# A change to a kernel

A Trainium2 kernel in Tile for eight cores. Each change is traced through the code before it is run; then its result is given, and at the end why.

## The inputs

From the reference program:

~~~python
kernel_name = 'mk_vit_tower_cls_d1_tok_img2048_r4_435e9f'
~~~

The reference program's inputs, by name, type and shape, before any split over the cores:

~~~text
x: bfloat16 [8, 256, 64, 2]
cls_tok: bfloat16 [1, 1, 512]
L0_tok_log_dt: bfloat16 [256]
L0_tok_B_ri: bfloat16 [256, 64, 2]
L0_tok_inv_A_real: bfloat16 [256, 64]
L0_tok_A_imag: bfloat16 [256, 64]
L0_attn_Wq: bfloat16 [512, 512]
L0_attn_bq: bfloat16 [512]
L0_attn_Wk: bfloat16 [512, 512]
L0_attn_bk: bfloat16 [512]
L0_attn_Wv: bfloat16 [512, 512]
L0_attn_bv: bfloat16 [512]
L0_attn_Wo: bfloat16 [512, 512]
L0_attn_bo: bfloat16 [512]
L0_attn_spiral_weight: bfloat16 [16]
L0_attn_helix_rotation: bfloat16 [512]
L0_ffn_router_w: bfloat16 [512, 8]
L0_ffn_router_b: bfloat16 [8]
L0_ffn_expert_w: bfloat16 [8, 512, 512]
L0_ffn_expert_b: bfloat16 [8, 512]
L0_ffn_out_w: bfloat16 [512, 512]
L0_ffn_out_b: bfloat16 [512]
~~~

## The kernel

This version passes the check below. Parts that the changes do not touch are left out, as marked.

~~~python
import contextlib
import numpy as np
import ml_dtypes
from concourse import bass, mybir
from concourse.kernels.custom_comms.mesh import (
    tile_mesh_allgather_device,
    tile_mesh_alltoall_device,
)
AF = mybir.ActivationFunctionType
ALU = mybir.AluOpType
AX = mybir.AxisListType
BF = mybir.dt.bfloat16
# ... lines 13 to 15 left out
PI = float(np.pi)
# ... lines 17 to 24 left out
def _consts():
    ident = np.eye(128, dtype=np.float32)
    p = np.arange(128)
    mask_a = np.zeros((128, 4, 128), np.float32)
    mask_b = np.zeros((128, 4, 128), np.float32)
    for j in range(4):
        mask_a[p, j, 32 * (p // 32) + j] = 1.0
        mask_b[:, j, :] = mask_a[:, j, :].T
    return np.concatenate(
        [ident, mask_a.reshape(128, 512), mask_b.reshape(128, 512)], axis=1
    ).astype(ml_dtypes.bfloat16)
def kernel(tc, ins, outs):
    nc = tc.nc
    out = outs[0]
    V, S, G, T, SY = nc.vector, nc.scalar, nc.gpsimd, nc.tensor, nc.sync
    ET = mybir.EngineType
    const_dram = nc.inline_tensor(_consts(), name="kconst")
    with contextlib.ExitStack() as st:
# ... lines 43 to 59 stand in the diff
            return T.matmul(o, lhsT=l, rhs=r, start=start, stop=stop, **kw)
        S.preload_act_table_set("natural_log_exp_and_others")
        par = sb.tile([32, 257], BF, name="par")
        xin = sb.tile([128, 2, 128], BF, name="xin")
        cst = sb.tile([128, 1152], BF, name="cst")
        vec = sb.tile([64, 128], BF, name="vec")
        SY.dma_start(out=par[:, 0:64], in_=ins["L0_tok_inv_A_real"][:, :])
        SY.dma_start(
            out=par[:, 256:257],
            in_=ins["L0_tok_log_dt"][:].rearrange("(h o) -> h o", o=1),
        )
        SY.dma_start(out=cst[:, 0:128], in_=const_dram[:, 0:128])
        SY.dma_start(out=par[:, 64:128], in_=ins["L0_tok_A_imag"][:, :])
        SY.dma_start(
            out=par[:, 128:256],
            in_=ins["L0_tok_B_ri"][:, :, :].rearrange("h n r -> h (n r)"),
        )
        xrows = ins["x"][:, :, :, :].rearrange("c h n r -> (c h) (n r)")
# ... lines 78 to 142 stand in the diff
        tabs = [sb.tile([128, 2, 16, 8], F32, name=f"tab{t}") for t in range(3)]
        for t in range(2):
            V.memset(tabs[t][:, 0, :, 0:1], 1.0)
            V.memset(tabs[t][:, 1, :, 0:1], 0.0)
        ones = sb.tile([128, 128], BF, name="ones")
        V.memset(ones[:, :], 1.0)
        mean_w = sb.tile([128, 128], BF, name="mean_w")
        V.memset(mean_w[:, :], 1.0 / 512)
        nms = [sb.tile([128, 2, 128], BF, name=f"nm{j}") for j in range(4)]
# ... lines 152 to 155 left out
        ptp = mm_tile([128, 5, 16], name="ptp")
        cols = [
            par[:, 0:64],
            par[:, 256:257].to_broadcast([32, 64]),
# ... lines 160 to 163 left out
        for f, ap in enumerate(cols):
            for hp in range(2):
                mm(
                    ptp[64 * hp : 64 * hp + 64, f, :],
                    ap,
                    ident[0:32, 16 * hp : 16 * hp + 16],
# ... lines 170 to 172 left out
        ctp = mm_tile([128, 2, 16, 8], name="ctp")
        for ri in range(2):
            for t in range(2):
                for hp in range(2):
                    mm(
                        ctp[64 * hp : 64 * hp + 64, ri, :, 4 * t : 4 * t + 4].rearrange(
                            "p h c -> p c h"
                        ),
                        xin[:, t, ri::2],
                        ident.rearrange("p (c h) -> p c h", c=4)[
                            :, :, 16 * hp : 16 * hp + 16
                        ],
                        True,
                        True,
# ... lines 187 to 193 stand in the diff
                    T.transpose(
                        tp[:, k2, ko * 128 : ko * 128 + 128],
                        wn[nm][:, ko, ki * 128 : ki * 128 + 128],
                        ident,
                    )
            S.copy(wT[nm][:, 2 * half : 2 * half + 2, :], tp[:, :, :])
        e2 = sb.tile([128, 2, 16], F32, name="e2")
        S.activation(e2[:, :, :], ptp[:, 0:2, :], AF.Exp)
        cb16 = sb.tile([128, 2, 16, 8, 2], BF, name="cb16")
        for ri in range(2):
            S.mul(
                cb16[:, ri, :, :, :].rearrange("p h c d -> p (h c) d"),
                ctp[:, ri, :, :]
                .rearrange("p h c -> p (h c)")
                .unsqueeze(2)
                .to_broadcast([128, 128, 2]),
                1.0 if ri == 0 else -1.0,
            )
        dt = e2[:, 1, :]
        py = sb.tile([128, 2, 16], F32, name="py")
        at = sb.tile([128, 16], F32, name="at")
        V.tensor_tensor(at[:, :], e2[:, 0, :], dt, ALU.mult)
        V.tensor_tensor(py[:, 1, :], ptp[:, 2, :], dt, ALU.mult)
        V.tensor_scalar(py[:, 0, :], at[:, :], 2.0, None, ALU.add)
        sq = sb.tile([128, 2, 16], F32, name="sq")
        V.tensor_tensor(sq[:, :, :], py[:, :, :], py[:, :, :], ALU.mult)
        den = sb.tile([128, 16], F32, name="den")
        V.tensor_tensor(den[:, :], sq[:, 0, :], sq[:, 1, :], ALU.add)
        inv = sb.tile([128, 16], F32, name="inv")
        V.reciprocal(inv[:, :], den[:, :])
        g2 = sb.tile([128, 2, 16], F32, name="g2")
        V.tensor_tensor(
            g2[:, :, :],
            py[:, :, :],
            inv[:, :].unsqueeze(1).to_broadcast([128, 2, 16]),
            ALU.mult,
        )
        pw = [sb.tile([128, 2, 16], F32, name=f"pw{k}") for k in range(9)]
        V.tensor_scalar(pw[0][:, 0, :], g2[:, 0, :], 4.0, -1.0, ALU.mult, ALU.add)
        V.tensor_scalar(pw[0][:, 1, :], g2[:, 1, :], 4.0, None, ALU.mult)
        def square_ops(k):
            q2 = wk.tile([128, 2, 16], F32, name="q2")
            yield V.tensor_tensor(q2[:, :, :], pw[k][:, :, :], pw[k][:, :, :], ALU.mult)
            yield V.scalar_tensor_tensor(
                pw[k + 1][:, 1, :], pw[k][:, 0, :], 2.0, pw[k][:, 1, :], ALU.mult, ALU.mult
            )
            yield V.tensor_tensor(
                pw[k + 1][:, 0, :], q2[:, 0, :], q2[:, 1, :], ALU.subtract
            )
        def cmul_ops(eng, tab, k, w, pfx):
            shp = [128, 2, 16, k]
            ta = wk.tile([128, 2, 16, 4], F32, name=pfx + "ta")
            tb = wk.tile([128, 2, 16, 4], F32, name=pfx + "tb")
            wr = w[:, 0, :].unsqueeze(1).unsqueeze(3).to_broadcast(shp)
            wi = w[:, 1, :].unsqueeze(1).unsqueeze(3).to_broadcast(shp)
            yield eng.tensor_tensor(ta[:, :, :, 0:k], tab[:, :, :, 0:k], wr, ALU.mult)
            yield eng.tensor_tensor(tb[:, :, :, 0:k], tab[:, :, :, 0:k], wi, ALU.mult)
            yield eng.tensor_tensor(
                tab[:, 0, :, k : 2 * k], ta[:, 0, :, 0:k], tb[:, 1, :, 0:k], ALU.subtract
            )
            yield eng.tensor_tensor(
                tab[:, 1, :, k : 2 * k], ta[:, 1, :, 0:k], tb[:, 0, :, 0:k], ALU.add
            )
        def e_ops():
            gd = sb.tile([128, 2, 16], F32, name="gd")
            yield V.scalar_tensor_tensor(
# ... lines 260 to 262 left out
                dt.unsqueeze(1).to_broadcast([128, 2, 16]),
                ALU.mult,
                ALU.mult,
            )
            be = sb.tile([128, 2, 2, 16], F32, name="be")
            for b in range(2):
                yield V.tensor_tensor(
                    be[:, b, :, :],
                    ptp[:, 3:5, :],
                    gd[:, b, :].unsqueeze(1).to_broadcast([128, 2, 16]),
                    ALU.mult,
                )
            yield V.tensor_tensor(
                tabs[2][:, 0, :, 0], be[:, 0, 0, :], be[:, 1, 1, :], ALU.subtract
            )
            yield V.tensor_tensor(
                tabs[2][:, 1, :, 0], be[:, 0, 1, :], be[:, 1, 0, :], ALU.add
# ... lines 280 to 288 left out
        def run(*gens):
            for g in gens:
                for _ in g:
# ... lines 292 to 295 left out
        def tab_ops(eng, t, k, pfx):
            return cmul_ops(eng, tabs[t], 1 << k, pw[3 * t + k][:, :, :], pfx)
        weave(chain(square_ops(0), square_ops(1), square_ops(2)), e_ops())
        run(tab_ops(G, 0, 0, "g"), tab_ops(G, 0, 1, "g"), tab_ops(G, 0, 2, "g"))
        tb16 = sb.tile([128, 2, 16, 8], BF, name="tb16")
        G.tensor_copy(tb16[:, :, :, :], tabs[0][:, :, :, :])
        weave(
            chain(square_ops(3), square_ops(4), square_ops(5), square_ops(6), square_ops(7)),
            chain(tab_ops(V, 1, 0, "v"), tab_ops(V, 1, 1, "v"), tab_ops(V, 1, 2, "v")),
        )
        run(tab_ops(V, 2, 0, "v"), tab_ops(V, 2, 1, "v"), tab_ops(V, 2, 2, "v"))
        ub16 = sb.tile([128, 2, 16, 8, 2], BF, name="ub16")
# ... lines 308 to 314 stand in the diff
            .rearrange("p r h c -> p (r h c)")
# ... lines 316 to 328 stand in the diff
        def pln(tile, ri):
            return (
                tile[:, ri, :, :]
                .rearrange("p h (a b) -> p h a b", b=2)
                .unsqueeze(2)
                .to_broadcast(SHP)
            )
        def prod(eng, a, ra, b, rb_, name):
            t = sb.tile(SHP, BF, name=name)
            eng.tensor_tensor(t[:], dup(a, ra), pln(b, rb_), ALU.mult)
            return t
        l_ii = prod(G, ub16, 1, tb16, 1, "l_ii")
        r_ir = prod(G, cb16, 1, vb16, 0, "r_ir")
        l_ri = prod(V, ub16, 0, tb16, 1, "l_ri")
        l_ir = prod(V, ub16, 1, tb16, 0, "l_ir")
# ... lines 344 to 377 stand in the diff
        recv = sb.tile([128, 8, 4, 32], BF, name="recv")
# ... lines 379 to 418 stand in the diff
            def like(ap):
                if len(shape) == 3:
                    return ap.rearrange("p (a b) -> p a b", b=shape[2])
                return ap
            mp = mm_tile([128, 512], name="lnm")
            vp = mm_tile([128, 512], name="lnv")
            mpv = mp[:, 0:n]
            vpv = vp[:, 0:n]
            for j in range(4):
                if j % 2 == 0:
                    V.tensor_tensor(like(sqt[:, j, :]), xs[j], xs[j], ALU.mult)
                else:
                    S.activation(like(sqt[:, j, :]), xs[j], AF.Square)
            for j in range(4):
                mm(like(mpv), mean_w[:, :], xs[j], j == 0, j == 3)
            for j in (0, 2, 1, 3):
                mm(vpv, mean_w[:, :], sqt[:, j, :], j == 0, j == 3)
            xc = sb.tile([128, 4, n + n % 2], BF, name=pfx + "xc", tag="lnxc")
            msq = sb.tile([128, n], F32, name=pfx + "msq", tag="lnmsq")
            S.activation(msq[:, :], mpv, AF.Square)
            var = sb.tile([128, n], F32, name=pfx + "var", tag="lnvar")
            V.tensor_tensor(like(xc[:, 0, 0:n]), xs[0], like(mpv), ALU.subtract)
            V.tensor_tensor(var[:, :], vpv, msq[:, :], ALU.subtract)
            V.tensor_scalar(var[:, :], var[:, :], 0.0, None, ALU.max)
            lnv = sb.tile([128, n], F32, name=pfx + "lnv", tag="lnlnv")
            S.activation(lnv[:, :], var[:, :], AF.Ln, bias=eps[:, :])
            rstd = sb.tile([128, n + n % 2], BF, name=pfx + "rstd", tag="lnrstd")
            S.activation(rstd[:, 0:n], lnv[:, :], AF.Exp, scale=-0.5)
            for j in range(1, 4):
                V.tensor_tensor(like(xc[:, j, 0:n]), xs[j], like(mpv), ALU.subtract)
            for j in range(4):
                V.tensor_tensor(dst[j], xc[:, j, 0:n], rstd[:, 0:n], ALU.mult)
        xn = sb.tile([128, 4, 258], BF, name="xn")
        layernorm(
            [clsb[:, j : j + 1] for j in range(4)],
            1,
# ... lines 455 to 460 stand in the diff
        for m in range(4):
            for j in range(4):
                mm(
                    bop[:, m : m + 1],
                    wT["Wo"][:, j, m * 128 : m * 128 + 128],
                    bvb[:, j : j + 1],
                    j == 0,
# ... lines 468 to 474 stand in the diff
            [xn[:, j, 0:256] for j in range(4)],
            "a",
        )
        qT = sb.tile([128, 4, 258], BF, name="qT")
        kT = sb.tile([128, 4, 258], BF, name="kT")
        qblk = sb.tile([128, 4, 128], BF, name="qblk")
        kblk = sb.tile([128, 4, 128], BF, name="kblk")
        def proj_qk(m):
            qp = mm_tile([128, 257], name="qp")
            for k in range(4):
                mm(
# ... lines 486 to 491 left out
            S.activation(
                qT[:, m, 0:257],
                qp[:, :],
                AF.Identity,
                scale=gq[:, m : m + 1],
                bias=bqg[:, m : m + 1],
            )
            kp = mm_tile([128, 257], name="kp")
            for k in range(4):
                mm(
                    kp[:, :],
                    wT["Wk"][:, k, m * 128 : m * 128 + 128],
                    xn[:, k, 0:257],
# ... lines 505 to 517 stand in the diff
            )
            G.tensor_scalar(
                qblk[:, m, :], mask_a[:, m, :], qT[:, m, 256:257], None, ALU.mult
            )
        vv = sb.tile([128, 2, 512], BF, name="vv")
        vblk = sb.tile([128, 4, 128], BF, name="vblk")
        def proj_v(t):
            vp = mm_tile([128, 512], name="vp")
            for k in range(4):
                mm(
                    vp[:, :],
                    xn[:, k, t * 128 : t * 128 + 128]
                    if t < 2
                    else xn[:, k, 256:257].to_broadcast([128, 128]),
                    wT["Wv"][:, k, :],
                    k == 0,
                    k == 3,
                )
            if t < 2:
                S.copy(vv[:, t, :], vp[:, :])
            else:
                vc = sb.tile([128, 4, 128], BF, name="vc")
                S.copy(vc[:].rearrange("p j d -> p (j d)"), vp[:, :])
                G.tensor_tensor(vblk[:, :, :], vc[:, :, :], mask_b, ALU.mult)
# ... lines 542 to 568 stand in the diff
                mm(
                    ck[:, t, :],
                    qT[:, j, t * 128 : t * 128 + 128],
                    kblk[:, j, j::32],
                    True,
                    True,
                )
            V.tensor_tensor(nms[j][:, :, j::32], cm[j][:, :, :], ck[:, :, :], ALU.max)
            tpp = mm_tile([128, 2, 128], BF, name="tpp")
            for t in range(2):
                T.transpose(tpp[:, t, :], nms[j][:, t, :], ident)
# ... lines 580 to 614 stand in the diff
            for j in range(4):
                mm(sqp[:, :], qblk[:, j, :], kT[:, j, 0:257], j == 0, j == 3)
            V.tensor_reduce(nqb[:, :], sqp[:, :], AX.X, ALU.max, negate=True)
            diag = sb.tile([128, 128], BF, name="diag")
            G.tensor_scalar(diag[:, :], ident, nqb[:, :], None, ALU.mult)
            scq = mm_tile([128, 2, 128], name="scq")
            for t in range(2):
                for j in range(4):
                    mm(
                        scq[:, t, :],
                        kT[:, j, t * 128 : t * 128 + 128],
                        qblk[:, j, :],
                        j == 0,
                        False,
                    )
                mm(scq[:, t, :], ones[:, :], diag[:, :], False, True)
            for t in range(2):
                S.activation(
                    pT[:, t, :, 256].rearrange("p (j i) -> p j i", i=4),
                    scq[:, t, :].rearrange("p (i r) -> p r i", i=4)[:, 0:4, :],
                    AF.Exp,
                )
        pTk = [sb.tile([128, 258], BF, name=f"pTk{g}") for g in range(2)]
        def cls_key(g):
            pkp = mm_tile([128, 257], name="pkp")
            for j2 in range(2):
                j = 2 * g + j2
                mm(pkp[:, :], kblk[:, j, :], qT[:, j, 0:257], j2 == 0, False)
            mm(pkp[:, 256:257], ident, nqb[:, :], False, False)
            for j2 in range(2):
                j = 2 * g + j2
                mm(pkp[:, 0:256], ident, nmt[j][:, 0:256], False, j2 == 1)
            S.activation(pTk[g][:, 0:257], pkp[:, :], AF.Exp)
        aT = sb.tile([128, 4, 258], BF, name="aT")
        def pv(j):
            op = mm_tile([128, 257], name="op")
            dp = mm_tile([128, 257], name="dp")
            for dst, first, den_ in ((dp, mask_b[:, j, :], True), (op, vblk[:, j, :], False)):
                mm(dst[:, :], first, pTk[j // 2][:, 0:257], True, True)
                for t in range(2):
                    for i in range(4):
                        h = 4 * j + i
                        mm(
                            dst[32 * i : 32 * i + 32, :],
                            ones[:, 0:32] if den_ else vv[:, t, 32 * h : 32 * h + 32],
                            pT[:, t, h, 0:257],
                            False,
                            t == 1,
# ... lines 663 to 709 stand in the diff
                ident,
                recv[:, :, m, :],
                True,
                False,
                skip_group_check=True,
            )
            mm(
                wp(m)[:, 256:257],
                ident,
                clsb[:, m : m + 1],
                False,
                False,
                skip_group_check=True,
            )
        for j in range(4):
            if j == 3:
                pv(3)
            for m in range(4):
                mm(
                    wp(m),
# ... lines 730 to 733 left out
                    skip_group_check=True,
                )
        for m in range(4):
            if m % 2 == 0:
                V.tensor_scalar(
                    h2[:, m, 0:257], wp(m), bo2[:, m : m + 1], None, ALU.add
                )
            else:
                S.activation(
                    h2[:, m, 0:257], wp(m), AF.Identity, bias=bo2[:, m : m + 1]
                )
        for m in range(4):
            G.tensor_scalar(
                h2b[:, m, 0:257], h2[:, m, 0:257], vt[:, 20 + m : 21 + m], None, ALU.add
            )
        x2 = sb.tile([128, 4, 258], BF, name="x2")
        layernorm(
            [h2[:, j, 0:257] for j in range(4)],
            257,
            [x2[:, j, 0:257] for j in range(4)],
# ... lines 754 to 760 stand in the diff
            mm(lp[:, t, :], ones[0:1, :], rb[:, :], True, False)
            for j in range(4):
                mm(
                    lp[:, t, :],
                    x2[:, j, starts[t] : starts[t] + 128],
                    rw[:, j, :],
# ... lines 767 to 813 stand in the diff
        lg = sb.tile([128, 3, 8], F32, name="lg")
        V.tensor_copy(lg[:, :, :], lp[:, :, :])
        m8 = sb.tile([128, 3, 8], F32, name="m8")
# ... lines 817 to 819 left out
        V.tensor_tensor(dl[:, :], m8[:, :, 0], m8[:, :, 1], ALU.subtract)
        th = sb.tile([128, 3], F32, name="th")
        S.activation(th[:, :], dl[:, :], AF.Tanh, scale=0.5)
        k1 = sb.tile([128, 3, 8], F32, name="k1")
        k2 = sb.tile([128, 3, 8], F32, name="k2")
        V.tensor_tensor(
            k1[:, :, :], lg[:, :, :], m8[:, :, 0:1].to_broadcast([128, 3, 8]), ALU.is_ge
        )
        V.tensor_tensor(
            k2[:, :, :], lg[:, :, :], m8[:, :, 1:2].to_broadcast([128, 3, 8]), ALU.is_ge
        )
        g_lo = sb.tile([128, 3], F32, name="g_lo")
        V.tensor_scalar(g_lo[:, :], th[:, :], -0.5, 0.5, ALU.mult, ALU.add)
        V.tensor_tensor(
            k1[:, :, :], k1[:, :, :], th[:, :].unsqueeze(2).to_broadcast([128, 3, 8]), ALU.mult
        )
        V.tensor_tensor(
            k1[:, :, :], k1[:, :, :], g_lo[:, :].unsqueeze(2).to_broadcast([128, 3, 8]), ALU.add
        )
        gt = sb.tile([128, 3, 8], BF, name="gt")
# ... lines 840 to 876 stand in the diff
                    h2b[:, m, t0 : t0 + n],
                    ident,
                    m == 0,
# ... lines 880 to 926 stand in the diff
~~~

## The check

Each version is built for the chip and then run in the instruction-level simulator with its race detector on. The run must end, and the outputs must be finite and agree with the reference within bounds. A version can fail by a data race, a semaphore race, a deadlock, NaN or inf, wrong values, a read of memory that it has not written, or a refusal by the build. The simulator fills memory that was never written with NaN and refuses most reads of bytes that still belong to an earlier tile. Tile gives a tile its slot at its first write; tiles of one tag take their slots in the order in which the code first writes them, while other ready work may be reordered; a deadlock over slots is found when the kernel is built.

## Change 1, to the kernel above

~~~diff
--- before.py
+++ after.py
@@ -43,17 +43,14 @@
         sb = st.enter_context(tc.tile_pool(name="sb", bufs=1))
         rot = st.enter_context(tc.tile_pool(name="rot", bufs=3))
         wk = st.enter_context(tc.tile_pool(name="wk", bufs=2))
-        ps = st.enter_context(
-            tc.tile_pool(name="ps", bufs=3, space=bass.MemoryType.PSUM)
-        )
         pm = st.enter_context(
-            tc.tile_pool(name="pm", bufs=2, space=bass.MemoryType.PSUM)
+            tc.tile_pool(name="pm", bufs=8, space=bass.MemoryType.PSUM)
         )
         st.enter_context(
-            tc.manual_schedule(engines={ET.PE, ET.DVE, ET.Activation, ET.Pool})
-        )
-        def sc_tile(shape, dt=F32, name="sc"):
-            return ps.tile(shape, dt, tag="sc", name=name)
+            tc.manual_schedule(
+                engines={ET.PE, ET.DVE, ET.Activation, ET.Pool, ET.SP}
+            )
+        )
         def mm_tile(shape, dt=F32, name="mm"):
             return pm.tile(shape, dt, tag="mm", name=name)
         def mm(o, l, r, start, stop, **kw):
@@ -78,65 +75,66 @@
         G.dma_start(
             out=xin[:, :, :], in_=xrows.rearrange("(t p) f -> p t f", p=128)
         )
-        names = [
-            "L0_attn_bq",
-            "L0_attn_bk",
-            "L0_attn_bv",
-            "L0_attn_bo",
-            "L0_attn_helix_rotation",
-            "L0_ffn_out_b",
-        ]
-        for i, nm in enumerate(names):
-            G.dma_start(
-                out=vec[4 * i : 4 * i + 4, :],
-                in_=ins[nm][:].rearrange("(j p) -> j p", p=128),
-            )
-        G.dma_start(
-            out=vec[24:28, :],
-            in_=ins["cls_tok"][:, :, :].rearrange("a b (j p) -> (a b j) p", p=128),
-        )
-        G.dma_start(
-            out=vec[28:60, :],
-            in_=ins["L0_ffn_expert_b"][:, :].rearrange("e (j p) -> (e j) p", p=128),
-        )
-        spir = sb.tile([4, 4], BF, name="spir")
-        G.dma_start(
-            out=spir[:, :],
-            in_=ins["L0_attn_spiral_weight"][:].rearrange("(j i) -> j i", i=4),
-        )
-        rb = sb.tile([1, 8], BF, name="rb")
-        G.dma_start(
-            out=rb[:, :],
-            in_=ins["L0_ffn_router_b"][:].rearrange("(o e) -> o e", o=1),
-        )
         WN = ("Wq", "Wk", "Wv", "Wo")
         wn = {}
         wn2 = [
             sb.tile([128, 2, 4, 512], BF, name=f"wn{i}", tag=f"wide{i}") for i in range(2)
         ]
-        for i, nm in enumerate(WN):
-            wn[nm] = wn2[i // 2][:, i % 2]
+        def load_w(i):
+            wn[WN[i]] = wn2[i // 2][:, i % 2]
             SY.dma_start(
-                out=wn[nm],
-                in_=ins["L0_attn_" + nm][:, :].rearrange("(k p) f -> p k f", p=128),
-            )
+                out=wn[WN[i]],
+                in_=ins["L0_attn_" + WN[i]][:, :].rearrange("(k p) f -> p k f", p=128),
+            )
+        load_w(0)
+        names = [
+            "L0_attn_helix_rotation",
+            "L0_attn_bq",
+            "L0_attn_bk",
+            "L0_attn_bv",
+            "L0_attn_bo",
+            "L0_ffn_out_b",
+        ]
+        for i, nm in enumerate(names):
+            SY.dma_start(
+                out=vec[4 * i : 4 * i + 4, :],
+                in_=ins[nm][:].rearrange("(j p) -> j p", p=128),
+            )
+        SY.dma_start(
+            out=vec[24:28, :],
+            in_=ins["cls_tok"][:, :, :].rearrange("a b (j p) -> (a b j) p", p=128),
+        )
+        SY.dma_start(
+            out=vec[28:60, :],
+            in_=ins["L0_ffn_expert_b"][:, :].rearrange("e (j p) -> (e j) p", p=128),
+        )
+        spir = sb.tile([4, 4], BF, name="spir")
+        SY.dma_start(
+            out=spir[:, :],
+            in_=ins["L0_attn_spiral_weight"][:].rearrange("(j i) -> j i", i=4),
+        )
+        load_w(1)
+        load_w(2)
+        load_w(3)
         SY.dma_start(out=cst[:, 128:], in_=const_dram[:, 128:])
+        rb = sb.tile([1, 8], BF, name="rb")
+        SY.dma_start(
+            out=rb[:, :],
+            in_=ins["L0_ffn_router_b"][:].rearrange("(o e) -> o e", o=1),
+        )
         rw = sb.tile([128, 4, 8], BF, name="rw")
         SY.dma_start(
             out=rw[:, :, :],
             in_=ins["L0_ffn_router_w"][:, :].rearrange("(k p) e -> p k e", p=128),
         )
-        ew = sb.tile([128, 8, 4, 512], BF, name="ew")
-        for e in range(8):
+        ew = [sb.tile([128, 4, 512], BF, name=f"ew{e}") for e in range(8)]
+        def load_e(e):
             SY.dma_start(
-                out=ew[:, e, :, :],
+                out=ew[e][:, :, :],
                 in_=ins["L0_ffn_expert_w"][e, :, :].rearrange("(k p) f -> p k f", p=128),
             )
-        ow = sb.tile([128, 4, 512], BF, name="ow")
-        SY.dma_start(
-            out=ow[:, :, :],
-            in_=ins["L0_ffn_out_w"][:, :].rearrange("(k p) f -> p k f", p=128),
-        )
+        load_e(0)
+        load_e(1)
         ident = cst[:, 0:128]
         mask_a = cst[:, 128:640].rearrange("p (j c) -> p j c", j=4)
         mask_b = cst[:, 640:1152].rearrange("p (j c) -> p j c", j=4)
@@ -187,7 +185,7 @@
                     )
         wT = {nm: sb.tile([128, 4, 512], BF, name="t" + nm) for nm in WN}
         def w_transpose(nm, half):
-            tp = sc_tile([128, 2, 512], BF, name="tp")
+            tp = mm_tile([128, 2, 512], BF, name="tp")
             for k2 in range(2):
                 ki = 2 * half + k2
                 for ko in range(4):
@@ -308,7 +306,38 @@
         vb16 = sb.tile([128, 2, 16, 8], BF, name="vb16")
         w_transpose("Wq", 0)
         w_transpose("Wq", 1)
-        w_transpose("Wk", 0)
+        spx = sb.tile([4, 128], BF, name="spx")
+        G.tensor_copy(
+            spx[:, :].rearrange("j (i r) -> j i r", i=4),
+            spir[:, :].unsqueeze(2).to_broadcast([4, 4, 32]),
+        )
+        vps = mm_tile([128, 64], BF, name="vps")
+        T.transpose(vps[:, 0:60], vec[0:60, :], ident[0:60, 0:60])
+        T.transpose(vps[:, 60:64], spx[:, :], ident[0:4, 0:4])
+        vt = sb.tile([128, 64], F32, name="vt")
+        S.copy(vt[:, :], vps[:, :])
+        bvb = sb.tile([128, 4], BF, name="bvb")
+        G.tensor_copy(bvb[:, :], vt[:, 12:16])
+        clsb = sb.tile([128, 4], BF, name="clsb")
+        G.tensor_copy(clsb[:, :], vt[:, 24:28])
+        MAG = 12582912.0
+        fr = sb.tile([128, 4], F32, name="fr")
+        rn = sb.tile([128, 4], F32, name="rn")
+        G.tensor_scalar(fr[:, :], vt[:, 0:4], 1.0 / PI, None, ALU.mult)
+        G.tensor_scalar(rn[:, :], fr[:, :], MAG, None, ALU.add)
+        G.tensor_scalar(rn[:, :], rn[:, :], -MAG, None, ALU.add)
+        G.tensor_tensor(fr[:, :], fr[:, :], rn[:, :], ALU.subtract)
+        sn = sb.tile([128, 4], F32, name="sn")
+        def vec_tail():
+            S.activation(sn[:, :], fr[:, :], AF.Sin, scale=2 * PI * (1 - 2e-7))
+            S.preload_act_table_set("natural_log_exp_and_others")
+            G.tensor_scalar(
+                sn[:, :], sn[:, :], 0.5 / float(np.sqrt(32.0)), None, ALU.mult
+            )
+            G.tensor_tensor(gq[:, :], sn[:, :], vt[:, 60:64], ALU.mult)
+            G.tensor_tensor(bqg[:, :], vt[:, 4:8], gq[:, :], ALU.mult)
+        gq = sb.tile([128, 4], F32, name="gq")
+        bqg = sb.tile([128, 4], F32, name="bqg")
         S.copy(
             ub16[:, :, :, :, :].rearrange("p r h c d -> p (r h c) d"),
             tabs[1][:, :, :, :]
@@ -316,13 +345,15 @@
             .unsqueeze(2)
             .to_broadcast([128, 256, 2]),
         )
+        w_transpose("Wk", 0)
         S.copy(vb16[:, 0, :, :], tabs[2][:, 0, :, :])
         S.mul(vb16[:, 1, :, :], tabs[2][:, 1, :, :], -1.0)
+        vec_tail()
         w_transpose("Wk", 1)
         w_transpose("Wv", 0)
-        w_transpose("Wv", 1)
         lt = sb.tile([128, 2, 16, 8, 4, 2], BF, name="lt")
-        rt = sb.tile([128, 2, 16, 8, 4, 2], BF, name="rt")
+        rt = sb.tile([128, 1, 16, 8, 4, 2], BF, name="rt")
+        rt1 = [sb.tile([128, 8, 8, 4, 2], BF, name=f"rt1{i}") for i in range(2)]
         SHP = [128, 16, 8, 4, 2]
         def dup(tile, ri):
             return tile[:, ri, :, :, :].unsqueeze(3).to_broadcast(SHP)
@@ -344,34 +375,39 @@
         V.tensor_tensor(lt[:, 1], l_ri[:], l_ir[:], ALU.add)
         l_rr = prod(V, ub16, 0, tb16, 0, "l_rr")
         r_rr = prod(V, cb16, 0, vb16, 0, "r_rr")
+        V.tensor_tensor(lt[:, 0], l_rr[:], l_ii[:], ALU.subtract)
         r_ii = prod(V, cb16, 1, vb16, 1, "r_ii")
-        V.tensor_tensor(lt[:, 0], l_rr[:], l_ii[:], ALU.subtract)
         V.tensor_tensor(rt[:, 0], r_rr[:], r_ii[:], ALU.subtract)
         r_ri = prod(V, cb16, 0, vb16, 1, "r_ri")
-        V.tensor_tensor(rt[:, 1, 0:8], r_ri[:, 0:8], r_ir[:, 0:8], ALU.add)
-        V.tensor_tensor(rt[:, 1, 8:16], r_ri[:, 8:16], r_ir[:, 8:16], ALU.add)
-        kps = sc_tile([128, 2, 16, 32], name="kps")
-        send = sb.tile([128, 8, 4, 32], BF, name="send")
+        V.tensor_tensor(rt1[0][:], r_ri[:, 0:8], r_ir[:, 0:8], ALU.add)
+        V.tensor_tensor(rt1[1][:], r_ri[:, 8:16], r_ir[:, 8:16], ALU.add)
+        send_t = sb.tile([128, 2048], BF, name="send", tag="ow")
+        send = send_t[:, 0:1024].rearrange("p (c j h) -> p c j h", c=8, j=4)
+        kps = [mm_tile([128, 2, 8, 32], name="kps") for _ in range(2)]
         ltv = lt[:].rearrange("p r h u a b -> p r h (u a b)")
         for ri in range(2):
             for hh in range(16):
+                h8 = hh % 8
                 for s in range(2):
                     for hp in range(2):
+                        rows = slice(64 * hp, 64 * hp + 64)
                         mm(
-                            kps[64 * s : 64 * s + 64, hp, hh, :],
-                            ltv[64 * hp : 64 * hp + 64, ri, hh, :],
-                            rt[64 * hp : 64 * hp + 64, ri, hh, :, :, s],
-                            ri == 0 and hh == 0,
+                            kps[hh // 8][64 * s : 64 * s + 64, hp, h8, :],
+                            ltv[rows, ri, hh, :],
+                            rt[rows, 0, hh, :, :, s]
+                            if ri == 0
+                            else rt1[hh // 8][rows, h8, :, :, s],
+                            ri == 0 and h8 == 0,
                             ri == 1,
                             skip_group_check=True,
                         )
-                if ri == 1 and hh in (7, 15):
+                if ri == 1 and h8 == 7:
                     h0 = hh - 7
                     for hp in range(2):
                         eng = V.tensor_copy if hp == 0 else S.copy
                         eng(
                             send[:, :, :, 16 * hp + h0 : 16 * hp + h0 + 8],
-                            kps[:, hp, h0 : h0 + 8, :].rearrange(
+                            kps[hh // 8][:, hp, :, :].rearrange(
                                 "p h (c j) -> p c j h", c=8
                             ),
                         )
@@ -379,40 +415,17 @@
         tile_mesh_alltoall_device(
             tc,
             recv[:].rearrange("p r j h -> p r (j h)"),
-            send[:].rearrange("p r j h -> p r (j h)"),
+            send_t[:, 0:1024].rearrange("p (r f) -> p r f", r=8),
             "R p S f -> S p R f",
             replica_groups=GROUPS,
         )
-        spx = sb.tile([4, 128], BF, name="spx")
-        V.tensor_copy(
-            spx[:, :].rearrange("j (i r) -> j i r", i=4),
-            spir[:, :].unsqueeze(2).to_broadcast([4, 4, 32]),
-        )
-        vps = mm_tile([128, 64], BF, name="vps")
-        T.transpose(vps[:, 0:60], vec[0:60, :], ident[0:60, 0:60])
-        T.transpose(vps[:, 60:64], spx[:, :], ident[0:4, 0:4])
-        vt = sb.tile([128, 64], F32, name="vt")
-        V.tensor_copy(vt[:, :], vps[:, :])
-        bvb = sb.tile([128, 4], BF, name="bvb")
-        V.tensor_copy(bvb[:, :], vps[:, 8:12])
-        clsb = sb.tile([128, 4], BF, name="clsb")
-        V.tensor_copy(clsb[:, :], vps[:, 24:28])
-        MAG = 12582912.0
-        fr = sb.tile([128, 4], F32, name="fr")
-        rn = sb.tile([128, 4], F32, name="rn")
-        V.tensor_scalar(fr[:, :], vt[:, 16:20], 1.0 / PI, None, ALU.mult)
-        V.tensor_scalar(rn[:, :], fr[:, :], MAG, None, ALU.add)
-        V.tensor_scalar(rn[:, :], rn[:, :], -MAG, None, ALU.add)
-        V.tensor_tensor(fr[:, :], fr[:, :], rn[:, :], ALU.subtract)
-        sn = sb.tile([128, 4], F32, name="sn")
-        S.activation(sn[:, :], fr[:, :], AF.Sin, scale=2 * PI * (1 - 2e-7))
-        S.preload_act_table_set("natural_log_exp_and_others")
-        gq = sb.tile([128, 4], F32, name="gq")
-        V.scalar_tensor_tensor(
-            gq[:, :], sn[:, :], 0.5 / float(np.sqrt(32.0)), vt[:, 60:64], ALU.mult, ALU.mult
-        )
-        bqg = sb.tile([128, 4], F32, name="bqg")
-        V.tensor_tensor(bqg[:, :], vt[:, 0:4], gq[:, :], ALU.mult)
+        ow = sb.tile([128, 4, 512], BF, name="ow", tag="ow")
+        SY.dma_start(
+            out=ow[:, :, :],
+            in_=ins["L0_ffn_out_w"][:, :].rearrange("(k p) f -> p k f", p=128),
+        )
+        for e in range(2, 8):
+            load_e(e)
         def layernorm(xs, n, dst, pfx):
             shape = list(xs[0].shape)
             sqt = sb.tile([128, 4, n], BF, name=pfx + "sq", tag="lnsq")
@@ -455,6 +468,7 @@
             [xn[:, j, 256:257] for j in range(4)],
             "c",
         )
+        w_transpose("Wv", 1)
         w_transpose("Wo", 0)
         w_transpose("Wo", 1)
         bop = mm_tile([128, 4], name="bop")
@@ -468,7 +482,7 @@
                     j == 3,
                 )
         bo2 = sb.tile([128, 4], F32, name="bo2")
-        V.tensor_tensor(bo2[:, :], bop[:, :], vt[:, 12:16], ALU.add)
+        V.tensor_tensor(bo2[:, :], bop[:, :], vt[:, 16:20], ALU.add)
         layernorm(
             [recv[:, :, j, :] for j in range(4)],
             256,
@@ -505,13 +519,13 @@
                     k == 0,
                     k == 3,
                 )
-            if m < 2:
+            if True:
                 V.tensor_scalar(
-                    kT[:, m, 0:257], kp[:, :], vt[:, 4 + m : 5 + m], None, ALU.add
+                    kT[:, m, 0:257], kp[:, :], vt[:, 8 + m : 9 + m], None, ALU.add
                 )
             else:
                 S.activation(
-                    kT[:, m, 0:257], kp[:, :], AF.Identity, bias=vt[:, 4 + m : 5 + m]
+                    kT[:, m, 0:257], kp[:, :], AF.Identity, bias=vt[:, 8 + m : 9 + m]
                 )
             G.tensor_scalar(
                 kblk[:, m, :], mask_a[:, m, :], kT[:, m, 256:257], None, ALU.mult
@@ -542,27 +556,22 @@
         pT = sb.tile([128, 2, 16, 258], BF, name="pT", tag="big")
         nmt = [sb.tile([128, 258], BF, name=f"nmt{j}") for j in range(4)]
         cm = [sb.tile([128, 2, 4], F32, name=f"cm{j}") for j in range(4)]
-        def s1(u):
-            j, ip = divmod(u, 2)
-            t1 = sc_tile([128, 2, 2, 256], name="s1")
-            for t in range(2):
-                for i2 in range(2):
-                    i = 2 * ip + i2
-                    rows = slice(32 * i, 32 * i + 32)
-                    mm(
-                        t1[:, i2, t, :],
-                        qT[rows, j, t * 128 : t * 128 + 128],
-                        kT[rows, j, 0:256],
-                        True,
-                        True,
-                        tile_position=(32 * i, 0),
-                    )
-            V.tensor_reduce(
-                cm[j][:, :, 2 * ip : 2 * ip + 2].rearrange("p t i -> p i t"),
-                t1[:, :, :, :],
-                AX.X,
-                ALU.max,
-            )
+        def s1(j, t):
+            tl = [mm_tile([128, 2, 256], name="s1") for _ in range(2)]
+            for i in range(4):
+                rows = slice(32 * i, 32 * i + 32)
+                mm(
+                    tl[i // 2][:, i % 2, :],
+                    qT[rows, j, t * 128 : t * 128 + 128],
+                    kT[rows, j, 0:256],
+                    True,
+                    True,
+                    tile_position=(32 * i, 0),
+                )
+            for ip in range(2):
+                V.tensor_reduce(
+                    cm[j][:, t, 2 * ip : 2 * ip + 2], tl[ip][:, :, :], AX.X, ALU.max
+                )
         def negmax(j):
             ck = mm_tile([128, 2, 4], name="ck")
             for t in range(2):
@@ -580,35 +589,33 @@
             S.mul(
                 nmt[j][:, 0:256].rearrange("p (t s) -> p t s", t=2), tpp[:, :, :], -1.0
             )
-        def s2(u):
-            j, ip = divmod(u, 2)
-            t2 = sc_tile([128, 2, 2, 256], name="s2")
-            for t in range(2):
-                for i2 in range(2):
-                    i = 2 * ip + i2
-                    rows = slice(32 * i, 32 * i + 32)
-                    mm(
-                        t2[:, i2, t, :],
-                        kT[rows, j, t * 128 : t * 128 + 128],
-                        qT[rows, j, 0:256],
-                        True,
-                        False,
-                        tile_position=(32 * i, 0),
-                    )
-                    mm(
-                        t2[:, i2, t, :],
-                        ones[rows, :],
-                        nmt[j][rows, 0:256],
-                        False,
-                        True,
-                        tile_position=(32 * i, 0),
-                    )
-            h = 4 * j + 2 * ip
-            S.activation(
-                pT[:, :, h : h + 2, 0:256].rearrange("p t h s -> p h t s"),
-                t2[:, :, :, :],
-                AF.Exp,
-            )
+        def s2(j, t):
+            tl = [mm_tile([128, 2, 256], name="s2") for _ in range(2)]
+            for i in range(4):
+                rows = slice(32 * i, 32 * i + 32)
+                mm(
+                    tl[i // 2][:, i % 2, :],
+                    kT[rows, j, t * 128 : t * 128 + 128],
+                    qT[rows, j, 0:256],
+                    True,
+                    False,
+                    tile_position=(32 * i, 0),
+                    skip_group_check=True,
+                )
+            for i in range(4):
+                rows = slice(32 * i, 32 * i + 32)
+                mm(
+                    tl[i // 2][:, i % 2, :],
+                    ones[rows, :],
+                    nmt[j][rows, 0:256],
+                    False,
+                    True,
+                    tile_position=(32 * i, 0),
+                    skip_group_check=True,
+                )
+            for ip in range(2):
+                h = 4 * j + 2 * ip
+                S.activation(pT[:, t, h : h + 2, 0:256], tl[ip][:, :, :], AF.Exp)
         nqb = sb.tile([128, 1], BF, name="nqb")
         def cls_query():
             sqp = mm_tile([128, 257], name="sqp")
@@ -663,47 +670,49 @@
                             tile_position=(0, 32 * i),
                             skip_group_check=True,
                         )
+            ld = wk.tile([128, 257], F32, name="ld")
             rc = wk.tile([128, 257], F32, name="rc")
-            V.reciprocal(rc[:, :], dp[:, :])
+            S.activation(ld[:, :], dp[:, :], AF.Ln)
+            S.activation(rc[:, :], ld[:, :], AF.Exp, scale=-1.0)
             V.tensor_tensor(aT[:, j, 0:257], op[:, :], rc[:, :], ALU.mult)
         proj_qk(0)
         proj_qk(1)
-        s1(0)
-        s1(1)
-        s1(2)
+        s1(0, 0)
+        s1(0, 1)
         proj_qk(2)
+        proj_v(0)
+        s1(1, 0)
+        negmax(0)
+        s2(0, 0)
+        s1(1, 1)
+        s2(0, 1)
         proj_qk(3)
-        proj_v(0)
-        negmax(0)
-        s2(0)
-        s1(3)
+        s1(2, 0)
+        negmax(1)
+        s2(1, 0)
+        s1(2, 1)
+        s2(1, 1)
         proj_v(1)
+        cls_query()
+        s1(3, 0)
+        cls_key(0)
+        negmax(2)
+        s2(2, 0)
+        s1(3, 1)
+        s2(2, 1)
         proj_v(2)
-        s2(1)
-        s1(4)
-        negmax(1)
-        s2(2)
-        cls_query()
-        s1(5)
-        cls_key(0)
-        s2(3)
         pv(0)
-        s1(6)
-        negmax(2)
-        s2(4)
-        s1(7)
-        s2(5)
+        negmax(3)
+        s2(3, 0)
+        s2(3, 1)
+        cls_key(1)
         pv(1)
-        negmax(3)
-        s2(6)
-        cls_key(1)
-        s2(7)
         pv(2)
         h2 = sb.tile([128, 4, 258], BF, name="h2")
         h2b = sb.tile([128, 4, 258], BF, name="h2b")
-        wps = [sc_tile([128, 2, 512], name=f"wp{g}") for g in range(2)]
+        wps = [mm_tile([128, 512], name=f"wp{m}") for m in range(4)]
         def wp(m):
-            return wps[m // 2][:, m % 2, 0:257]
+            return wps[m][:, 0:257]
         for m in range(4):
             mm(
                 wp(m)[:, 0:256].rearrange("p (r h) -> p r h", r=8),
@@ -754,7 +763,6 @@
             "b",
         )
         S.preload_act_table_set("gelu_apprx_tanh_and_others")
-        TOK = [(0, 128), (128, 64), (192, 65)]
         lp = mm_tile([128, 3, 8], name="lp")
         starts = [0, 128, 129]
         for t in range(3):
@@ -767,47 +775,47 @@
                     False,
                     j == 3,
                 )
+        TOK = [(64, 193), (0, 64)]
         ep_of = {}
+        ge_of = {}
         def expert_mm(ti, e):
             t0, n = TOK[ti]
-            if n == 128:
-                t_ = mm_tile([128, 4, 128], name="ep")
-            else:
-                t_ = mm_tile([128, 4, 66], name="ep")
+            per = 2 if ti == 0 else 4
+            tl = [mm_tile([128, per, n], name="ep") for _ in range(4 // per)]
             for m in range(4):
                 for k in range(4):
                     mm(
-                        t_[:, m, 0:n],
-                        ew[:, e, k, m * 128 : m * 128 + 128],
+                        tl[m // per][:, m % per, :],
+                        ew[e][:, k, m * 128 : m * 128 + 128],
                         x2[:, k, t0 : t0 + n],
                         k == 0,
                         k == 3,
                     )
-            ep_of[ti, e] = t_
-        ge_of = {}
+            ep_of[ti, e] = tl
         def expert_act(ti, e):
             t0, n = TOK[ti]
-            ge = rot.tile([128, 4, 128], BF, name="ge")
-            t_ = ep_of[ti, e]
+            ge = rot.tile([128, 4, n + n % 2], BF, name="ge", tag=f"ge{ti}")
+            tl = ep_of[ti, e]
+            per = 2 if ti == 0 else 4
             for m in range(4):
                 S.activation(
                     ge[:, m, 0:n],
-                    t_[:, m, 0:n],
+                    tl[m // per][:, m % per, :],
                     AF.Gelu_apprx_tanh,
                     bias=vt[:, 28 + 4 * e + m : 29 + 4 * e + m],
                 )
             ge_of[ti, e] = ge
-        acc = sb.tile([128, 4, 258], BF, name="acc")
-        gb = sb.tile([128, 8, 258], BF, name="gb")
+        acc = [sb.tile([128, 4, 194 - 130 * ti], BF, name=f"acc{ti}") for ti in range(2)]
+        gb = [sb.tile([128, 258], BF, name=f"gb{e}") for e in range(8)]
         def expert_sum(ti, e):
             t0, n = TOK[ti]
             ge = ge_of[ti, e]
-            gbe = gb[:, e, t0 : t0 + n].unsqueeze(1).to_broadcast([128, 4, n])
-            a = acc[:, :, t0 : t0 + n]
+            gbe = gb[e][:, t0 : t0 + n].unsqueeze(1).to_broadcast([128, 4, n])
+            a = acc[ti][:, :, 0:n]
             if e == 0:
                 V.tensor_tensor(a, ge[:, :, 0:n], gbe, ALU.mult)
             else:
-                gm = rot.tile([128, 4, 128], BF, name="gm")
+                gm = rot.tile([128, 4, n + n % 2], BF, name="gm", tag=f"gm{ti}")
                 V.tensor_tensor(gm[:, :, 0:n], ge[:, :, 0:n], gbe, ALU.mult)
                 V.tensor_tensor(a, a, gm[:, :, 0:n], ALU.add)
         expert_mm(0, 0)
@@ -840,37 +848,32 @@
         V.tensor_tensor(gt[:, :, :], k1[:, :, :], k2[:, :, :], ALU.mult)
         expert_act(0, 0)
         expert_mm(0, 1)
-        for q in range(4):
-            gp = sc_tile([128, 2, 512], name="gp")
-            for k in range(2):
-                e = 2 * q + k
-                for t in range(3):
-                    n0, n1, rhs = (
-                        (t * 128, t * 128 + 128, ident)
-                        if t < 2
-                        else (256, 257, ident[:, 127:128])
-                    )
-                    mm(
-                        gp[:, k, n0:n1],
-                        gt[:, t, e : e + 1].to_broadcast([128, 128]),
-                        rhs,
-                        True,
-                        True,
-                    )
-            eng = S.copy if q == 1 else V.tensor_copy
-            eng(gb[:, 2 * q : 2 * q + 2, 0:257], gp[:, :, 0:257])
-            if q == 0:
-                expert_sum(0, 0)
-                expert_act(0, 1)
-        osb = [sb.tile([TOK[t][1], 512], BF, name=f"osb{t}") for t in range(3)]
+        def gate_bcast(e):
+            gp = mm_tile([128, 257], name="gp")
+            for t in range(3):
+                n0, n1, rhs = (
+                    (t * 128, t * 128 + 128, ident)
+                    if t < 2
+                    else (256, 257, ident[:, 127:128])
+                )
+                mm(
+                    gp[:, n0:n1],
+                    gt[:, t, e : e + 1].to_broadcast([128, 128]),
+                    rhs,
+                    True,
+                    True,
+                )
+            V.tensor_copy(gb[e][:, 0:257], gp[:, 0:257])
+        OUT = [(0, 64, 128), (0, 192, 65), (1, 0, 64)]
+        osb = [sb.tile([OUT[o][2], 512], BF, name=f"osb{o}") for o in range(3)]
         gall = [
-            sb.tile([TOK[t][1], 8, 512], BF, name=f"gall{t}", tag=("wide0", "wide1", "big")[t])
-            for t in range(3)
+            sb.tile([OUT[o][2], 8, 512], BF, name=f"gall{o}", tag=("wide0", "wide1", "big")[o])
+            for o in range(3)
         ]
         fps = {}
-        def out_resid(ti):
-            t0, n = TOK[ti]
-            fp = sc_tile([128, 512], name="fp")
+        def out_resid(o):
+            ti, t0, n = OUT[o]
+            fp = mm_tile([128, 512], name="fp")
             for m in range(4):
                 mm(
                     fp[0:n, m * 128 : m * 128 + 128],
@@ -880,47 +883,50 @@
                     False,
                     skip_group_check=True,
                 )
-            fps[ti] = fp
-        def out_proj(ti):
-            t0, n = TOK[ti]
-            fp = fps[ti]
+            fps[o] = fp
+        def out_proj(o):
+            ti, t0, n = OUT[o]
+            fp = fps[o]
+            a0 = t0 - TOK[ti][0]
             for m in range(4):
                 mm(
                     fp[0:n, :],
-                    acc[:, m, t0 : t0 + n],
+                    acc[ti][:, m, a0 : a0 + n],
                     ow[:, m, :],
                     False,
                     m == 3,
                     skip_group_check=True,
                 )
-            V.tensor_copy(osb[ti][:, 0:256], fp[0:n, 0:256])
-            S.copy(osb[ti][:, 256:512], fp[0:n, 256:512])
+            V.tensor_copy(osb[o][:, 0:256], fp[0:n, 0:256])
+            S.copy(osb[o][:, 256:512], fp[0:n, 256:512])
             tile_mesh_allgather_device(
                 tc,
-                gall[ti][:],
-                osb[ti][:],
+                gall[o][:],
+                osb[o][:],
                 "R p f -> S p R f",
                 replica_groups=GROUPS,
             )
-            np_ = min(n, 128 if ti == 0 else 64)
+            n_p = n - n % 2
             SY.dma_start(
-                out=out[:, 1 + t0 : 1 + t0 + np_, :].rearrange("r p f -> p r f"),
-                in_=gall[ti][0:np_, :, :],
-            )
-            if ti == 2:
-                SY.dma_start(out=out[:, 0, :].unsqueeze(0), in_=gall[ti][64:65, :, :])
-        seq = [(ti, e) for ti in range(3) for e in range(8)][2:]
-        prev = [(0, 1)]
-        for ti, e in seq:
-            expert_mm(ti, e)
-            if e == 0:
-                out_resid(ti - 1)
-            expert_act(ti, e)
-            p = prev.pop()
-            expert_sum(*p)
-            if p[1] == 7:
-                out_proj(p[0])
-            prev.append((ti, e))
-        out_resid(2)
-        expert_sum(2, 7)
+                out=out[:, 1 + t0 : 1 + t0 + n_p, :].rearrange("r p f -> p r f"),
+                in_=gall[o][0:n_p, :, :],
+            )
+            if n % 2:
+                SY.dma_start(out=out[:, 0, :].unsqueeze(0), in_=gall[o][64:65, :, :])
+        seq = [(0, e) for e in range(8)] + [(1, e) for e in range(8)]
+        for q in range(1, 17):
+            if q <= 8:
+                gate_bcast(q - 1)
+            expert_sum(*seq[q - 1])
+            if q < 16:
+                expert_act(*seq[q])
+            if q + 1 < 16:
+                expert_mm(*seq[q + 1])
+            if q == 8:
+                out_resid(0)
+                out_resid(1)
+                out_proj(0)
+                out_proj(1)
+            if q == 14:
+                out_resid(2)
         out_proj(2)
~~~

### Trace

1. The hunks, in order.
   - Pools: `ps` (3 slots of tag "sc") is removed, `pm` goes from 2 to 8 slots, and SP joins `manual_schedule`.
   - Loads: the vector loads move from GpSimd to SP with a new row order in `vec`. `ew` becomes eight tiles, and `ow` moves later.
   - `w_transpose` takes an "mm" tile. The `spx`/`vps`/`vt`/`fr`/`sn`/`gq` block moves earlier, partly onto GpSimd and ScalarE.
   - `rt` is split into `rt` and `rt1[0..1]`. `kps` becomes two tiles `[128, 2, 8, 32]`. `send` shares tag "ow" with `ow`.
   - `w_transpose("Wv", 1)` moves, `bo2` reads `vt[:, 16:20]`, and `kT` reads `vt[:, 8 + m]`.
   - `s1` and `s2` now take `(j, t)`, with two one-bank tiles per call. `s2` issues four starts, then four accumulations.
   - `pv` takes the reciprocal through Ln and Exp. `wps` becomes four tiles.
   - The experts use two token groups, with `ep`, `ge`, `gm`, `acc` and `gb` split, and the output loop is rewritten.

2. Do all "mm" tiles fit one bank? `tp` is 2*512*2 = 2048 B, `kps` is 2*8*32*4 = 2048 B, `s1`/`s2` tiles are 2*256*4 = 2048 B, and `ep` is 2*193*4 = 1544 B or 4*64*4 = 1024 B. Eight slots of 2 KiB are exactly 16 KiB. Capacity closes.

3. Do the new `vec` rows match their readers? The order is helix 0-3, bq 4-7, bk 8-11, bv 12-15, bo 16-19, out_b 20-23, cls 24-27 and expert 28-59. `fr` reads 0:4, `bqg` 4:8, `kT` 8+m, `bvb` 12:16, `bo2` 16:20, `h2b` 20+m, `clsb` 24:28 and the expert bias 28+4e+m. All match. `gq` and `bqg` are created before the call `vec_tail()`. The GpSimd operands there are all SBUF, and `vps` is read by `S.copy`. This closes.

4. Could manual order on SP deadlock? `ow` takes the slot of `send_t` and therefore waits for the alltoall's reads. `load_e(2)` to `load_e(7)` queue behind it, and their consumers come later. The alltoall is issued before the `ow` load. Its internals are not printed, but no printed line makes it depend on `ow`. The slot sizes agree: 2048*2 = 4*512*2 = 4096 B. No cycle appears.

5. `kps`. Before, `[128, 2, 16, 32]` in fp32 gave `hp` a stride of 16*32*4 = 2048 B, so `hp` 0 and 1 lay in different banks. Now the stride is 8*32*4 = 1024 B, so both lie in one bank.
   - First trip, ri=0, hh=0, s=0: hp=0 writes `kps[0][0:64, 0, 0, :]` from rows 0-63 with start true. Then hp=1 writes `kps[0][0:64, 1, 0, :]` from rows 64-127, again with start true (`ri == 0 and h8 == 0`).
   - Question one: do these two matmuls run on different row tiles? `ltv[rows, ...]` starts at partition 0 or 64 with K=64, so they do. Both outputs are on partitions 0-63 of the same bank.
   - The Trainium skill's PSUM page states that two TensorE writes from different row tiles of one tiling mode into one bank and quadrant at once raise the collision error, or give wrong sums silently. Queue order does not separate them, because matmuls on different row groups overlap. Nothing between the two lines waits. This is a bank conflict.

6. Question two on the same lines: what do the two start flags do? By the PSUM page, `first_mm` clears the written bits over the whole 2 KiB bank on the quadrants written. The hp=1 start at h8=0 therefore clears the bits that hp=0 had just set, while its data remains.
   - At ri=0, hh=1 to 7, start is false and bits are clear, so the writes overwrite correctly.
   - At ri=1, hh=0, hp=0, the bit is clear, so the matmul overwrites and the ri=0 half of that sum is lost. The same happens at hh=8 in `kps[1]`, and for s=1 on partitions 64-127.
   - `skip_group_check=True` leaves this unrefused. The kernel itself relies on the bank-wide clear: `wp(m)[:, 256:257]` is first written with start false after a start on columns 0:256.

7. `s1`. Before, `t1[:, i2, t, :]` had an `i2` stride of 2*256*4 = 2048 B, so each row tile had its own bank. Now `tl[i // 2][:, i % 2, :]` puts i=0 (rows 0-31) and i=1 (rows 32-63) in one bank, and i=2 and i=3 in the other. The writes are adjacent, 256 columns wide, and cover all 128 output partitions.
   - With `tile_position=(32 * i, 0)` these are four different row tiles. i=0 and i=1 overlap in time and hit the same bank and quadrants. It repeats in all eight `s1` calls. No line orders them beyond the queue.

8. `s2` has the same placement. Its four starts run first: i=0 starts `tl[0][:, 0]`, then i=1 starts `tl[0][:, 1]` and clears the bank's bits. The second loop, with start false, writes `ones[rows, :]` times `nmt` for i=0 into columns whose bits are clear, so it overwrites the score. For i=1 the bits are set and it adds. Heads with even i would get exp of the negated maximum alone. That is finite or large, but wrong.

9. `pv` uses `tile_position=(0, 32 * i)`, which are column tiles on disjoint quadrants, and that is allowed. `ld` is the log of a softmax denominator, which is positive in intent. Ln and Exp share the preloaded set. It closes.

10. The experts. In group 0, `TOK[0]` is (64, 193), and `a0` is 0 and 128 for outputs 0 and 1, within 193. `acc[0]` is 194 wide and `acc[1]` is 64. At q=8, `expert_sum(0, 7)` precedes `out_proj(0)`. At q=14 `out_resid(2)` runs, and `expert_sum(1, 7)` at q=16 precedes `out_proj(2)`. `gate_bcast(q - 1)` writes `gb` before its first reader. At q=8 the open "mm" tiles are the four of `ep` (0,7) and (1,0)/(1,1) at most plus `fp`, and the order of releases on the engines is forward. It closes.

11. Ranking. The earliest fault is the `kps` pair of row tiles in one bank at the first trip, repeated more heavily in `s1` and `s2`. It arises during the run, in the PE's own overlap, before any output is compared. The overwritten partial sums of steps 6 and 8 would give wrong values if that conflict went unreported. The forecast is therefore failure, first by a PSUM bank conflict, with wrong values as the runner-up.

Verdict before the run: it fails with a data race (chance of passing: 8 in 100).

### Result

The version failed with a data race.

~~~text
concourse.bass_interp.WorkerRaceCondition: Worker process crashed during simulation: 1 (exit code 1), 2 (exit code 1), 3 (exit code 1), 4 (exit code 1), 5 (exit code 1), 6 (exit code 1), 7 (exit code 1), 8 (exit code 1)
Worker 1 raised bass_rust.PsumBankConflict: PSUM bank conflict (core 0): PE WRITE(kps_425) and the earlier PE WRITE(kps_425) both use PSUM bank 7, partitions 0-31, and nothing orders them: the earlier instruction is PE instruction #122 and engine PE is only synchronized with PE instructions through #88. PSUM collision: two Tensor Engine matmuls from different row tiles (stationary operands at SBUF partitions 0 and 64, tiling mode 64x64) write the same PSUM bank quadrant (partitions 0-63 and 0-63) without ordering. The PE array runs different row tiles of one tiling mode concurrently; on trn2 t [cut]
Prior Instruction I-427 :  PE Matmult wait:S[DVE_88]>=81 out=[dt.float32@kps_425_set:[[512, 64], [1, 32]]] in=[dt.bfloat16@rt_400_set:[[1024, 64], [2, 32]], dt.bfloat16@lt_399_set:[[2048, 64], [1, 64]]] start_tensor_calc=True stop_tensor_calc=False tile_size=(64, 64) tile_position=(0, 0) ldweights=False  layer=timed_kernel
Current Instruction I-428 :  PE Matmult out=[dt.float32@kps_425_set+256:[[512, 64], [1, 32]]] in=[dt.bfloat16@rt_400_set+65536:[[1024, 64], [2, 32]], dt.bfloat16@lt_399_set+131072:[[2048, 64], [1, 64]]] start_tensor_calc=True stop_tensor_calc=False tile_size=(64, 64) tile_position=(64, 0) ldweights=False  layer=timed_kernel
Prior Instruction Traceback:
File "kernel.py", line 394, in kernel
mm(
File "kernel.py", line 57, in mm
return T.matmul(o, lhsT=l, rhs=r, start=start, stop=stop, **kw)
~~~

## Trying a fix

Step 5 found it: `kps_425`, bank 7, is written by I-427 (PE #122, tile (0, 0)) and I-428 (tile (64, 0), offset +256), stationary partitions 0 and 64. Steps 7 and 8 name the same slip in `s1` and `s2`. The patch gives each row tile its own bank.

~~~diff
--- before.py
+++ after.py
@@ -384,5 +384,7 @@
         send_t = sb.tile([128, 2048], BF, name="send", tag="ow")
         send = send_t[:, 0:1024].rearrange("p (c j h) -> p c j h", c=8, j=4)
-        kps = [mm_tile([128, 2, 8, 32], name="kps") for _ in range(2)]
+        kps = [
+            [mm_tile([128, 8, 32], name="kps") for _ in range(2)] for _ in range(2)
+        ]
         ltv = lt[:].rearrange("p r h u a b -> p r h (u a b)")
         for ri in range(2):
@@ -393,5 +395,5 @@
                         rows = slice(64 * hp, 64 * hp + 64)
                         mm(
-                            kps[hh // 8][64 * s : 64 * s + 64, hp, h8, :],
+                            kps[hh // 8][hp][64 * s : 64 * s + 64, h8, :],
                             ltv[rows, ri, hh, :],
                             rt[rows, 0, hh, :, :, s]
@@ -408,5 +410,5 @@
                         eng(
                             send[:, :, :, 16 * hp + h0 : 16 * hp + h0 + 8],
-                            kps[hh // 8][:, hp, :, :].rearrange(
+                            kps[hh // 8][hp][:, :, :].rearrange(
                                 "p h (c j) -> p c j h", c=8
                             ),
@@ -558,9 +560,9 @@
         cm = [sb.tile([128, 2, 4], F32, name=f"cm{j}") for j in range(4)]
         def s1(j, t):
-            tl = [mm_tile([128, 2, 256], name="s1") for _ in range(2)]
+            tl = [mm_tile([128, 256], name="s1") for _ in range(4)]
             for i in range(4):
                 rows = slice(32 * i, 32 * i + 32)
                 mm(
-                    tl[i // 2][:, i % 2, :],
+                    tl[i][:, :],
                     qT[rows, j, t * 128 : t * 128 + 128],
                     kT[rows, j, 0:256],
@@ -569,7 +571,7 @@
                     tile_position=(32 * i, 0),
                 )
-            for ip in range(2):
+            for i in range(4):
                 V.tensor_reduce(
-                    cm[j][:, t, 2 * ip : 2 * ip + 2], tl[ip][:, :, :], AX.X, ALU.max
+                    cm[j][:, t, i : i + 1], tl[i][:, :], AX.X, ALU.max
                 )
         def negmax(j):
@@ -591,9 +593,9 @@
             )
         def s2(j, t):
-            tl = [mm_tile([128, 2, 256], name="s2") for _ in range(2)]
+            tl = [mm_tile([128, 256], name="s2") for _ in range(4)]
             for i in range(4):
                 rows = slice(32 * i, 32 * i + 32)
                 mm(
-                    tl[i // 2][:, i % 2, :],
+                    tl[i][:, :],
                     kT[rows, j, t * 128 : t * 128 + 128],
                     qT[rows, j, 0:256],
@@ -606,5 +608,5 @@
                 rows = slice(32 * i, 32 * i + 32)
                 mm(
-                    tl[i // 2][:, i % 2, :],
+                    tl[i][:, :],
                     ones[rows, :],
                     nmt[j][rows, 0:256],
@@ -614,7 +616,6 @@
                     skip_group_check=True,
                 )
-            for ip in range(2):
-                h = 4 * j + 2 * ip
-                S.activation(pT[:, t, h : h + 2, 0:256], tl[ip][:, :, :], AF.Exp)
+            for i in range(4):
+                S.activation(pT[:, t, 4 * j + i, 0:256], tl[i][:, :], AF.Exp)
         nqb = sb.tile([128, 1], BF, name="nqb")
         def cls_query():
~~~

Four `kps` tiles and four tiles per `s1` or `s2` call give every row tile its own bank, so one start no longer clears another sum's bits. Each group takes four of eight slots, and its readers precede later demands in the code, so no slot cycle is expected. The main risk is a fault further on, in the shared "ow" slot, the reordered loads or the new expert split, which the early conflict hid. Chance of passing: 85 in 100.

The patched version passed the check.

The run confirms that one tile per row tile ends the reported conflict and that the check finds no fault in the patched version. It was not run on a chip. The `s1` and `s2` hunks were not tested alone. The patch cures the fault without added ordering. It gives up the two-head `V.tensor_reduce` and `S.activation` calls, leaves half of each such bank unused, and takes four slots per group.

## Why change 1 failed

The rule that decides the case stands on the Trainium skill's PSUM page: TensorE writes from different row tiles of one tiling mode must not meet in one bank and quadrant unordered. Before the change the spacing of 2048 B between the `hp` slices, not any ordering, kept these writes apart.

A chip would be harmed: the page measured error 1004 for such writes at 4 or more fp32 columns, and these have 32.

The trace in hindsight. Step 5 decided it, and it holds.

Step 10's list, "the four of `ep` (0,7) and (1,0)/(1,1) at most plus `fp`", leaves out the `gp` of `gate_bcast(7)`. With the two `fp` tiles the count is 4 + 2 + 1 = 7, still within eight slots.

Step 4 rested on collective internals that are not printed; the patched version kept the shared "ow" slot and passed.

Steps 6, 7 and 8 named further faults: lost partial sums in `kps`, row tiles sharing banks in `s1`, and cleared bits in `s2`. They follow from the code and the PSUM page, but no run showed them, as the first conflict stopped the run. The patched version has none of them: its `kps` has a tile per `hp` and half, and `tl[i]` gives every row tile of a call its own bank.

To carry over. When a PSUM tile is shrunk or split, recompute the byte stride between its slices: below 2048 B they may share a bank. Where their outputs also share a quadrant, check two things. Unordered writes from different row tiles of one tiling mode collide, and whatever the row tiles, a `start` clears the written bits of another group that is still accumulating.
